# A change to a kernel

A Trainium2 kernel in raw Bass. Each change is traced through the code before it is run; then its result is given, and at the end why.

## The inputs

From the reference program:

~~~python
kernel_name = 'mk_metaformer_d2_conv_nchw256_64aa11'
~~~

The reference program's inputs, by name, type and shape:

~~~text
x: float32 [4, 256, 32, 32]
L0_conv_ln_g: float32 [256]
L0_conv_ln_b: float32 [256]
L0_conv_w_in: float32 [256, 1024]
L0_conv_w_conv: float32 [512, 1, 3, 3]
L0_conv_b_conv: float32 [512]
L0_conv_w_xproj: float32 [4, 48, 512]
L0_conv_w_dt: float32 [4, 512, 16]
L0_conv_b_dt: float32 [4, 512]
L0_conv_A_log: float32 [4, 512, 16]
L0_conv_Ds: float32 [4, 512]
L0_conv_onorm_g: float32 [512]
L0_conv_onorm_b: float32 [512]
L0_conv_w_out: float32 [512, 256]
L0_ffn_Wr: float32 [256, 8]
L0_ffn_br: float32 [8]
L0_ffn_W1: float32 [8, 256, 256]
L0_ffn_b1: float32 [8, 256]
L0_ffn_g1: float32 [8, 256]
L0_ffn_be1: float32 [8, 256]
L0_ffn_m1: float32 [8, 256]
L0_ffn_v1: float32 [8, 256]
L0_ffn_W2: float32 [8, 256, 256]
L0_ffn_b2: float32 [8, 256]
L0_ffn_g2: float32 [8, 256]
L0_ffn_be2: float32 [8, 256]
L0_ffn_m2: float32 [8, 256]
L0_ffn_v2: float32 [8, 256]
L0_ffn_Wo: float32 [8, 256, 256]
L0_ffn_bo: float32 [8, 256]
L1_ffn_router_w: float32 [8, 256]
L1_ffn_w1: float32 [8, 682, 256]
L1_ffn_w2: float32 [8, 256, 682]
L1_ffn_w3: float32 [8, 682, 256]
~~~

## The kernel

This version passes the check below. Parts that the changes do not touch are left out, as marked.

~~~python
import concourse.bass as bass
from concourse import mybir
from contextlib import ExitStack
F32 = mybir.dt.float32
BF16 = mybir.dt.bfloat16
ALU = mybir.AluOpType
ACT = mybir.ActivationFunctionType
AX_X = mybir.AxisListType.X
P = 128
B, C, H, W = 4, 256, 32, 32
L = H * W
DI = 2 * C
DB = DI // P
NST = 16
NE = 8
# ... lines 16 to 27 stand in the diff
        def ps(name, shape):
            return ctx.enter_context(nc.psum_tensor("fr_" + name, shape, F32))
        def sem(name):
# ... lines 31 to 327 stand in the diff
    IMG = 16
    NG = B * IMG
    NK = NG // DB
    NU = NG * NST
    TB = L // P
# ... lines 333 to 337 left out
    DT_AT, DELTA_AT, TURN_AT, XP_AT, BT_AT, TAB_AT, TAB_SPAN = 1, 6, 10, (3, 6), 12, 3, 25
    with ExitStack() as ctx:
        numbers = []
        def sb(name, shape, dt=F32):
            return ctx.enter_context(nc.sbuf_tensor("sc_" + name, shape, dt))
        def ps(name, shape):
            return ctx.enter_context(nc.psum_tensor("sc_" + name, shape, F32))
        def sem(name):
            s = ctx.enter_context(nc.semaphore("sc_" + name))
            numbers.append(s.num)
            return s
        src = sb("src", [P, SRC, L])
        yacc = sb("yacc", [P, TB, DI])
        wx = sb("wx", [P, 4, DB, ROWS])
        wdt = sb("wdt", [ROWS, 4, DI])
# ... lines 353 to 357 left out
        ident = sb("ident", [P, P])
# ... lines 359 to 372 left out
        s_w, s_yst, s_cst, s_aexp = sem("weights_in"), sem("y_stored"), sem("consts"), sem("a_exp")
        s_out, s_back = sem("half_sum_out"), sem("half_sum_turned")
# ... lines 375 to 405 left out
        def halves(ap):
            return ap.rearrange("p (h l) -> p h l", h=2)
# ... lines 408 to 597 left out
        def _(act):
# ... lines 599 to 625 left out
            def softplus(g):
                _, k, c = info(g)
                bias = bdt[:, k, c:c + 1]
# ... lines 629 to 747 left out
        def _(dve):
# ... lines 749 to 755 left out
            op.then_inc(s_cst, 1)
            def scan(U):
# ... lines 758 to 772 left out
                dve.tensor_tensor_scan(ordered(out), ordered(decay), ordered(inputs), 0.0,
                                       ALU.mult, ALU.add).then_inc(s_h, 1)
            def outputs(U):
# ... lines 776 to 779 left out
                dve.tensor_tensor(hc[:, U % HCS, :], tile("x", U), crow[:, U % CRING, :], ALU.mult).then_inc(s_hv, 1)
            def drain(g):
# ... lines 782 to 791 left out
                dve.tensor_tensor(out, yps[:], out, ALU.add).then_inc(s_drd, 1)
# ... lines 793 to 801 left out
def mix_stage(nc, ysum_d, sz_d, xu_d, on_d, wout_d, ident, wr_d, br_d, x1, tn, w0, w0t):
    CB = C // P
    TB = L // P
    VT = 2 * DB
    with ExitStack() as ctx:
        def sb(name, shape, dt=F32):
            return ctx.enter_context(nc.sbuf_tensor("mx_" + name, shape, dt))
        def ps(name, shape):
            return ctx.enter_context(nc.psum_tensor("mx_" + name, shape, F32))
        def sem(name):
            return ctx.enter_context(nc.semaphore("mx_" + name))
# ... lines 813 to 819 stand in the diff
        bsu = sb("bsu", [P, TB, 6])
        mv = sb("mv", [P, 2, TB, 2])
        sd = sb("sd", [P, 2, TB])
        rs = sb("rs", [P, 2, TB])
        ong = sb("ong", [P, DB, 2])
# ... lines 825 to 827 left out
        ones = sb("ones", [1, P])
        eps = sb("eps", [P, 1])
# ... lines 830 to 833 left out
        tps = ps("tps", [P, 2, L // 2])
        outp = ps("outp", [P, TB, C])
        tbp = ps("tbp", [P, 2, L // 2])
        s_w, s_sz, s_xu, s_cst = sem("weights_in"), sem("sz_in"), sem("xu_in"), sem("consts")
        s_y = [sem(f"y_in{k}") for k in range(2)]
        s_bst, s_mv, s_sda, s_rsa = [sem("gate_" + n) for n in ("stats", "meanvar", "dev", "rdev")]
        s_yn, s_yt, s_yb, s_yg = sem("gate_normed"), sem("gate_turned"), sem("gate_affine"), sem("gated")
        s_out, s_x1 = sem("projected"), sem("x1")
        s_bsu, s_mw, s_sdb, s_rsb, s_tnt = [sem("tok_" + n) for n in ("stats", "meanvar", "dev", "rdev", "normed")]
        s_tb, s_tn = sem("tn_turned"), sem("tn")
        s_fs, s_lg, s_sm, s_ex, s_wt = sem("feat"), sem("logits"), sem("softmax"), sem("exp"), sem("w0t_psum")
        s_w0t = sem("w0t")
        def halves(ap):
            return ap.rearrange("p (h l) -> p h l", h=2)
        def lgp(t):
            return outp[:, 0, t * NE:(t + 1) * NE]
        def part(ap, v):
# ... lines 851 to 853 left out
        def _(sp):
# ... lines 855 to 857 left out
            for dst, s in ((ong, on_d), (wout, wout_d), (wr, wr_d), (br, br_d)):
                sp.dma_start(dst[:], s).then_inc(s_w, 16)
            sp.dma_start(sz[:], sz_d[0]).then_inc(s_sz, 16)
            sp.dma_start(xu[:], xu_d[0]).then_inc(s_xu, 16)
            y_in(1)
            for i in range(1, B):
# ... lines 864 to 867 left out
                sp.dma_start(sz[:], sz_d[i]).then_inc(s_sz, 16)
                sp.wait_ge(s_out, TB * i)
                sp.dma_start(xu[:], xu_d[i]).then_inc(s_xu, 16)
        @block.tensor
        def _(pe):
            def turns(i):
                for v in range(VT):
# ... lines 875 to 878 left out
                    for t in range(TB // 2):
                        mm = pe.transpose(tps[:, v % 2, t * P:(t + 1) * P],
                                          y[:, i % 2, h * (TB // 2) + t, c * P:(c + 1) * P], ident[:])
                    mm.then_inc(s_yt, 1)
            def project(i):
                pe.wait_ge(s_xu, 16 * i + 16)
                for t in range(TB):
                    if t % (TB // 2) == 0:
                        pe.wait_ge(s_yg, VT * i + DB * (t // (TB // 2) + 1))
                    if i > 0:
                        pe.wait_ge(s_x1, TB // 2 * (i - 1) + t // 2 + 1)
# ... lines 890 to 899 stand in the diff
                    c, h = u // 2, u % 2
                    if 2 * CB * i + u >= 2:
                        pe.wait_ge(s_tn, 2 * CB * i + u - 1)
                    for t in range(TB // 2):
                        mm = pe.transpose(tbp[:, u % 2, t * P:(t + 1) * P],
                                          tnt[:, h * (TB // 2) + t, c * P:(c + 1) * P], ident[:])
                    mm.then_inc(s_tb, 1)
            pe.wait_ge(s_w, 16 * 4)
            for i in range(B):
                turns(i)
                if i > 0:
                    turn_back(i - 1)
                project(i)
            turn_back(B - 1)
            pe.wait_ge(s_cst, 2)
            pe.wait_ge(s_fs, 4)
            for t in range(TB):
# ... lines 917 to 919 left out
                mm = pe.matmul(lgp(t), ones[0:1, :], br[:], start=False, stop=True)
            mm.then_inc(s_lg, 1)
            pe.wait_ge(s_sm, 5)
            for t in range(TB):
                mm = pe.transpose(tps[0:NE, t // 4, t % 4 * P:(t % 4 + 1) * P], w0[:, t, :], ident[:])
            mm.then_inc(s_wt, 1)
        @block.scalar
        def _(act):
            def deviation(i):
                act.wait_ge(s_mv, i + 1)
                act.activation(sd[:, 0, :], mv[:, 0, :, 1], ACT.Sqrt, bias=eps[:]).then_inc(s_sda, 1)
            def affine(i):
                if i > 0:
                    act.wait_ge(s_yg, VT * i)
                for v in range(VT):
                    c = v % DB
                    act.wait_ge(s_yt, VT * i + v + 1)
                    act.activation(part(ya, v), tps[:, v % 2, :], ACT.Identity, scale=ong[:, c, 0:1],
                                   bias=ong[:, c, 1:2]).then_inc(s_yb, 1)
            def residual(i):
                for t in range(0, TB, 2):
                    act.wait_ge(s_out, TB * i + t + 2)
                    act.activation(x1[:, i * TB + t:i * TB + t + 2, :], outp[:, t:t + 2, :], ACT.Copy).then_inc(s_x1, 1)
                act.wait_ge(s_mw, i + 1)
                act.activation(sd[:, 1, :], mv[:, 1, :, 1], ACT.Sqrt, bias=eps[:]).then_inc(s_sdb, 1)
            act.wait_ge(s_cst, 2)
            act.wait_ge(s_w, 16 * 4)
# ... lines 947 to 955 left out
            act.activation(w0t[:], tps[0:NE].rearrange("p a b -> p (a b)"), ACT.Copy).then_inc(s_w0t, 1)
# ... lines 957 to 968 left out
        def _(dve):
            def stats(i):
                dve.wait_ge(s_y[i % 2], 16 * (i // 2) + 16)
                if i > 0:
                    dve.wait_ge(s_sda, i)
                for t in range(TB):
                    op = dve.bn_stats(bst[:, t, :], y[:, i % 2, t, :])
                op.then_inc(s_bst, 1)
                dve.wait_ge(s_bst, i + 1)
                for t in range(TB):
                    op = dve.bn_aggr(mv[:, 0, t, :], bst[:, t, :])
                op.then_inc(s_mv, 1)
            def normalise(i):
                dve.wait_ge(s_sda, i + 1)
                dve.reciprocal(rs[:, 0, :], sd[:, 0, :]).then_inc(s_rsa, 1)
                dve.wait_ge(s_rsa, i + 1)
                for t in range(TB):
                    dve.tensor_scalar(y[:, i % 2, t, :], y[:, i % 2, t, :], mv[:, 0, t, 0:1], rs[:, 0, t:t + 1],
                                      ALU.subtract, ALU.mult).then_inc(s_yn, 1)
# ... lines 988 to 1006 left out
            def turned(i):
                for u in range(2 * CB):
                    c, h = u // 2, u % 2
                    dve.wait_ge(s_tb, 2 * CB * i + u + 1)
                    dve.tensor_copy(tn[:, c, i * L + h * (L // 2):i * L + (h + 1) * (L // 2)],
                                    tbp[:, u % 2, :]).then_inc(s_tn, 1)
# ... lines 1013 to 1048 left out
def soft_stage(nc, w1_d, w2_d, wo_d, bn_d, bo_d, tn, x1, w0, w0t, cleared_d, x2_d):
    CB = C // P
# ... lines 1051 to 1057 left out
    with ExitStack() as ctx:
        def sb(name, shape, dt=F32):
            return ctx.enter_context(nc.sbuf_tensor("so_" + name, shape, dt))
        def ps(name, shape):
            return ctx.enter_context(nc.psum_tensor("so_" + name, shape, F32))
        def sem(name):
            return ctx.enter_context(nc.semaphore("so_" + name))
# ... lines 1065 to 1071 left out
        eps = sb("eps", [P, 1])
# ... lines 1073 to 1086 left out
        s_w, s_eps, s_bn, s_sd = sem("weights_in"), sem("eps"), sem("bn_step"), sem("bn_dev")
# ... lines 1088 to 1293 left out
    CB = C // P
    TB = L // P
    HB = TB // 2
    with ExitStack() as ctx:
        def sb(name, shape, dt=F32):
            return ctx.enter_context(nc.sbuf_tensor("dc_" + name, shape, dt))
        def ps(name, shape):
            return ctx.enter_context(nc.psum_tensor("dc_" + name, shape, F32))
        def sem(name):
            return ctx.enter_context(nc.semaphore("dc_" + name))
# ... lines 1304 to 1312 left out
        bst = sb("bst", [P, 2, TB, 6])
        mv = sb("mv", [P, 2, TB, 2])
        sd = sb("sd", [P, 2, TB])
        rs = sb("rs", [P, 2, TB])
        nm = sb("nm", [P, 2, TB])
        eps = sb("eps", [P, 2])
# ... lines 1319 to 1327 left out
        s_w, s_cst = sem("weights_in"), sem("consts")
        s_st, s_mv, s_sd, s_rs, s_nm = [[sem(f"norm{r}_{n}") for r in range(2)] for n in
                                       ("stats", "meanvar", "dev", "rdev", "shift")]
# ... lines 1331 to 1336 left out
        def turned(rows, w):
            return rows.rearrange("(h t w) c -> w h t c", h=H, w=4)[w]
# ... lines 1339 to 1343 left out
            def x_in(i):
                for w in range(4):
                    sp.dma_start(xw[w * W:(w + 1) * W, i % 2], turned(x2_d[i], w)).then_inc(s_xw[i % 2], 16)
# ... lines 1347 to 1405 left out
            def deviation(i, r):
                act.wait_ge(s_mv[r], i + 1)
                act.activation(sd[:, r, :], mv[:, r, :, 1], ACT.Sqrt, bias=eps[:, r:r + 1]).then_inc(s_sd[r], 1)
            def normalise(i):
                act.wait_ge(s_nm[0], i + 1)
                for t in range(TB):
                    if i > 0 and t % HB == 0:
                        act.wait_ge(s_wp, 2 * (i - 1) + t // HB + 1)
                    act.activation(v[:, t, :], x1[:, i * TB + t, :], ACT.Identity, scale=rs[:, 0, t:t + 1],
                                   bias=nm[:, 0, t:t + 1]).then_inc(s_v, 1)
# ... lines 1416 to 1542 left out
SLOT_TILE = 256
# ... lines 1544 to 1547 left out
    TB, FULL = TOKEN_BLOCKS, B * L // SLOT_TILE
    with ExitStack() as ctx:
        def sb(name, shape, dt=F32):
            return ctx.enter_context(nc.sbuf_tensor("di_" + name, shape, dt))
        def ps(name, shape):
            return ctx.enter_context(nc.psum_tensor("di_" + name, shape, F32))
        def sem(name):
            return ctx.enter_context(nc.semaphore("di_" + name))
        table = sb("table", [P, FULL + TILES + 1])
        upper = sb("upper", [P, P])
        ones = sb("ones", [P, P])
# ... lines 1559 to 1571 left out
        before = ps("before", [P, TB, NE])
# ... lines 1573 to 1602 left out
            def spread(ap, dim, shape):
                return ap.unsqueeze(dim).to_broadcast(shape)
# ... lines 1605 to 1646 left out
    CB = C // P
# ... lines 1648 to 1659 left out
        def sb(name, shape, dt=F32):
            return ctx.enter_context(nc.sbuf_tensor("mo_" + name, shape, dt))
        def ps(name, shape):
            return ctx.enter_context(nc.psum_tensor("mo_" + name, shape, F32))
        def sem(name):
            return ctx.enter_context(nc.semaphore("mo_" + name))
# ... lines 1666 to 1671 left out
        xt = sb("xt", [P, 2, 2, CB, SLOT_TILE], F32R)
# ... lines 1673 to 1684 left out
        s_tp, s_xhi, s_xlo, s_up, s_a1 = [sem(n) for n in ("turned", "rows_hi", "rows_lo", "up_psum", "silu")]
# ... lines 1686 to 1743 left out
            def turn(t, j, r):
                pe.wait_ge(s_xr[j], 16 * r + 16)
                wait(pe, s_xlo, t)
                for c in range(CB):
                    for h in range(NB):
                        mm = pe.transpose(tp[:, c, h * P:(h + 1) * P], xr[j][:, h, c * P:(c + 1) * P], ident[:])
                mm.then_inc(s_tp, 1)
# ... lines 1751 to 1858 left out
def combine_stage(nc, ident, x1, slots, gsel, y_d, out_d):
    CB = C // P
    TB = L // P
    QB = TB // 2
    with ExitStack() as ctx:
        def sb(name, shape, dt=F32):
            return ctx.enter_context(nc.sbuf_tensor("co_" + name, shape, dt))
        def sem(name):
            return ctx.enter_context(nc.semaphore("co_" + name))
# ... lines 1868 to 1872 left out
        s_a0, s_acc, s_tp, s_xo = [sem(n) for n in ("first", "sum", "turned", "result")]
        s_out = [sem(f"stored{k}") for k in range(2)]
# ... lines 1875 to 1877 left out
        def _(sp):
            for b in range(B):
                sp.wait_ge(s_xo, 2 * b + 2)
                sp.dma_start(out_d[b].rearrange("(c p) l -> p c l", p=P), xo[:, b % 2]).then_inc(s_out[b % 2], 16)
            for k in range(2):
                sp.wait_ge(s_out[k], 16 * B // 2)
# ... lines 1884 to 1891 left out
        def _(pe):
            for q in range(2 * B):
                if q >= 2:
                    pe.wait_ge(s_xo, q - 1)
                for j in range(QB):
                    t = QB * q + j
                    pe.wait_ge(s_acc, t + 1)
                    for c in range(CB):
                        out = tp[:, q % 2, c, j * P:(j + 1) * P]
                        pe.matmul(out, x1[:, t, c * P:(c + 1) * P], ident[:], start=True, stop=False,
                                  is_transpose=True, skip_group_check=True)
                        mm = pe.matmul(out, acc[:, t % TB, c * P:(c + 1) * P], ident[:], start=False, stop=True,
                                       is_transpose=True, skip_group_check=True)
                mm.then_inc(s_tp, 1)
        @block.scalar
        def _(act):
            for t in range(TOKEN_BLOCKS):
# ... lines 1909 to 1911 left out
                act.activation(acc0[:, t % TB, :], y[:, t, 0, :], ACT.Copy, scale=gsel[:, 0, t:t + 1]).then_inc(s_a0, 1)
        @block.vector
        def _(dve):
            def result(q):
                b, h = q // 2, q % 2
                dve.wait_ge(s_tp, q + 1)
                if b >= 2:
                    dve.wait_ge(s_out[b % 2], 16 * (b // 2))
                dst = xo[:, b % 2].rearrange("p c (h w) -> p c w h", w=W)[:, :, h * (W // 2):(h + 1) * (W // 2), :]
                dve.tensor_copy(dst, tp[:, q % 2].rearrange("p c (w h) -> p c w h", h=H)).then_inc(s_xo, 1)
            for q in range(2 * B):
                for j in range(QB):
# ... lines 1924 to 1926 left out
                    if t >= TB:
                        dve.wait_ge(s_tp, (t - TB) // QB + 1)
                    dve.scalar_tensor_tensor(out=acc[:, t % TB, :], in0=y[:, t, 1, :], scalar=gsel[:, 1, t:t + 1],
                                             in1=acc0[:, t % TB, :], op0=ALU.mult, op1=ALU.add).then_inc(s_acc, 1)
                if q > 0:
# ... lines 1932 to 1939 stand in the diff
    rows_d = nc.dram_tensor("scratch_rows", [2, 2 * NST, L], F32, kind="Internal").ap()
    used = front_stage(nc, a["x"], a["w_in"], a["ln"], a["w_conv"], a["b_conv"], a["identity"], xu_d, xc_d, sz_d)
    with nc.Block() as block:
        @block.gpsimd
        def _(pool):
            pool.sem_clear(used)
    used = scan_stage(nc, xc_d, a["w_xproj"], a["w_dt"], a["b_dt"], a["A_log"], a["Ds"], a["identity"], rows_d, turn_d, ysum_d)
    sorted_d, y_d = [nc.dram_tensor(f"scratch_{n}", [TILES * SLOT_TILE, C], F32, kind="Internal").ap()
                     for n in ("sorted", "y")]
    x2_d, g_d = [nc.dram_tensor(f"scratch_{n}", [B, L, C], F32, kind="Internal").ap() for n in ("x2", "g")]
    with ExitStack() as ctx:
        def sb(name, shape, dt=F32, within=ctx):
            return within.enter_context(nc.sbuf_tensor("keep_" + name, shape, dt))
        T = B * L
        ident = sb("identity", [P, P])
        x1 = sb("residual", [P, TOKEN_BLOCKS, C])
        s_ident = ctx.enter_context(nc.semaphore("identity_in"))
        with nc.Block() as block:
            @block.sync
            def _(sp):
                sp.dma_start(ident[:], a["identity"]).then_inc(s_ident, 16)
# ... lines 1961 to 1964 left out
        with ExitStack() as layer0:
            tn = sb("normed", [P, C // P, T], within=layer0)
# ... lines 1967 to 1981 left out
def front_layout(x, w_in, ln_g, ln_b, w_conv, b_conv):
    import numpy as np
    xl = x.reshape(B, C // P, P, L).transpose(0, 2, 1, 3)
    win = w_in.reshape(C // P, P, 2 * DI).transpose(1, 0, 2)
    lng = np.stack([ln_g, ln_b], -1).reshape(C // P, P, 2).transpose(1, 0, 2)
    wcv = w_conv.reshape(DB, P, 9).transpose(1, 0, 2)
    bcv = b_conv.reshape(DB, P).T
# ... lines 1989 to 2038 left out
def kernel(**inputs):
# ... lines 2040 to 2043 left out
    conv = {k[8:]: t for k, t in v.items() if k.startswith("L0_conv_")}
# ... lines 2045 to 2069 left out
~~~

## The check

Each version is built for the chip and then run in the instruction-level simulator with its race detector on. The run must end, and the outputs must be finite and agree with the reference within bounds. A version can fail by a data race, a semaphore race, a deadlock, NaN or inf, wrong values, a read of memory that it has not written, or a refusal by the build. The simulator fills memory that was never written with NaN and refuses most reads of bytes that still belong to an earlier tile.

## Change 1, to the kernel above

~~~diff
--- before.py
+++ after.py
@@ -16,12 +16,21 @@
 R = C // 16
 def front_stage(nc, x_d, win_d, lng_d, wconv_d, bconv_d, ident_d, xu_d, xc_d, sz_d):
     CB = C // P
+    TB = L // P
     WP = W + 2
-    FREE = 16
-    PEB = 2
-    DVB = DB - PEB
-    XC = 2 * PEB + DVB
+    QT = 4
+    VX = 2 * DB
+    PEB = [1] * (B - 1) + [2]
+    DVMAX = DB - min(PEB)
+    FIRST = 11
+    E1, E2 = 1e-6, 1e-5
     numbers = []
+    def parts_to(i):
+        return sum(2 * n for n in PEB[:i])
+    def blocks_to(i):
+        return sum(DB - n for n in PEB[:i])
+    def taps_to(i):
+        return 9 * blocks_to(i)
     with ExitStack() as ctx:
         def sb(name, shape, dt=F32):
             return ctx.enter_context(nc.sbuf_tensor("fr_" + name, shape, dt))
@@ -31,297 +40,325 @@
             s = ctx.enter_context(nc.semaphore("fr_" + name))
             numbers.append(s.num)
             return s
-        x = sb("x", [P, CB, L])
-        xm = sb("xm", [P, CB, L])
-        sq = sb("sq", [P, CB, L])
-        u = sb("u", [P, CB, L])
-        xu = sb("xu", [P, CB, L])
+        x = sb("x", [P, 2, CB, L])
+        xt = sb("xt", [P, 2, TB, C])
+        xnt = sb("xnt", [P, TB, C])
+        xut = sb("xut", [P, TB, C])
         xn = sb("xn", [P, CB, L])
-        sd = sb("sd", [P, L // P])
-        rs = sb("rs", [P, L // P])
-        dg = sb("dg", [P, L // P, P])
+        bst = sb("bst", [P, TB, 6])
+        mv = sb("mv", [P, TB, 2])
+        sd = sb("sd", [P, 2, TB])
+        rs = sb("rs", [P, 2, TB])
+        nm = sb("nm", [P, 2, TB])
+        rs1 = sb("rs1", [P, TB])
         win = sb("win", [P, CB, 2 * DI])
         lng = sb("lng", [P, CB, 2])
         wcv = sb("wcv", [P, DB, 9])
         bcv = sb("bcv", [P, DB])
         ident = sb("ident", [P, P])
-        ones = sb("ones", [P, P])
-        mean = sb("mean", [P, P])
         eps = sb("eps", [P, 2])
-        dconv = sb("dconv", [P, PEB, 9, P])
-        xpad = sb("xpad", [P, DB, H + 2, WP])
-        cacc = sb("cacc", [P, DVB, L])
-        xco = sb("xco", [P, DB, L])
+        dconv = sb("dconv", [P, max(PEB), 9, P])
+        xpad = sb("xpad", [P, 2, DB, H + 2, WP])
+        cacc = sb("cacc", [P, DVMAX, L])
+        xco = sb("xco", [P, 2, DB, L])
         xct = sb("xct", [P, DB, L])
         sz = sb("sz", [P, DB, L])
-        stp = ps("stp", [P, 2, L // 2])
-        vap = ps("vap", [P, L // P])
-        xip = ps("xip", [P, L // 2])
+        xtp = ps("xtp", [P, 2, L // 2])
+        tbp = ps("tbp", [P, L // 2])
+        xip = ps("xip", [P, 2, L // 2])
         zp = ps("zp", [P, L // 2])
         cvp = ps("cvp", [P, 2, L // 2])
-        s_w, s_x, s_cst, s_dcv = sem("weights_in"), sem("x_in"), sem("consts"), sem("taps_built")
-        s_mean, s_xm, s_sq, s_var = sem("mean"), sem("centred"), sem("squared"), sem("var")
-        s_sd, s_rs, s_dg, s_rb, s_nrm = sem("dev"), sem("rdev"), sem("rdev_diag"), sem("rdev_bcast"), sem("normed")
-        s_xu, s_xust, s_xn = sem("xu"), sem("xu_stored"), sem("xn")
-        s_pxi, s_xi, s_pz, s_z, s_szst = (sem("xin_psum"), sem("xin"), sem("z_psum"), sem("z"), sem("sz_stored"))
-        s_pad = sem("border_zeroed")
-        s_tap = sem("taps")
-        s_pcv, s_xc, s_xcst = sem("conv_psum"), sem("xc"), sem("xc_stored")
-        s_xct, s_xtst = sem("xc_turned"), sem("xc_turned_stored")
+        s_w, s_id, s_cst, s_dcv, s_pad = sem("weights_in"), sem("ident_in"), sem("consts"), sem("taps_built"), sem("border_zeroed")
+        s_x = [sem(f"x_in{k}") for k in range(2)]
+        s_xtp, s_xt, s_bst, s_mv = sem("x_turn_psum"), sem("x_turned"), sem("stats"), sem("meanvar")
+        s_sd, s_rs, s_nm = sem("dev"), sem("rdev"), sem("shift")
+        s_xnt, s_tb, s_xn = sem("normed"), sem("turn_back_psum"), sem("xn")
+        s_xu, s_xust = sem("xu"), sem("xu_stored")
+        s_pxi, s_xi, s_pz, s_z, s_szst = sem("xin_psum"), sem("xin"), sem("z_psum"), sem("z"), sem("sz_stored")
+        s_tap, s_pcv = sem("taps"), sem("conv_psum")
+        s_xcp, s_xcd, s_xct = sem("xc_by_tensor"), sem("xc_by_taps"), sem("xc_turned")
+        s_xcst, s_xtst = [sem(f"xc_stored{k}") for k in range(2)], sem("xc_turned_stored")
         def halves(ap):
             return ap.rearrange("p (h l) -> p h l", h=2)
         block = ctx.enter_context(nc.Block())
-        def rounds(eng, body):
-            body(0, True, False)
-            body(1, True, True)
-            with eng.Fori(2, B) as i:
-                body(i, True, True)
-            body(B, False, True)
         @block.sync
         def _(sp):
-            for dst, s in ((win, win_d), (lng, lng_d), (wcv, wconv_d), (bcv, bconv_d), (ident, ident_d)):
+            def x_in(i):
+                sp.dma_start(x[:, i % 2], x_d[i]).then_inc(s_x[i % 2], 16)
+            def conv_stored(i):
+                sp.wait_ge(s_xcp, parts_to(i + 1))
+                sp.wait_ge(s_xcd, blocks_to(i + 1))
+                sp.dma_start(xc_d[i, 0], xco[:, i % 2]).then_inc(s_xcst[i % 2], 16)
+            def turned_stored(i):
+                sp.wait_ge(s_xct, DB * (i + 1))
+                sp.dma_start(xc_d[i, 1], xct[:]).then_inc(s_xtst, 16)
+            sp.dma_start(ident[:], ident_d).then_inc(s_id, 16)
+            x_in(0)
+            for dst, s in ((lng, lng_d), (wcv, wconv_d), (bcv, bconv_d), (win, win_d)):
                 sp.dma_start(dst[:], s).then_inc(s_w, 16)
-            sp.dma_start(x[:], x_d[0]).then_inc(s_x, 16)
-            def body(i, front, conv):
-                if front:
-                    sp.wait_ge(s_xu, i + 1)
-                    sp.dma_start(xu_d[i], xu[:]).then_inc(s_xust, 16)
-                    if not (isinstance(i, int) and i == B - 1):
-                        nxt = i + 1
-                        sp.dma_start(x[:], x_d[nxt]).then_inc(s_x, 16)
-                if conv:
-                    sp.wait_ge(s_xc, XC * i + FREE)
-                    sp.dma_start(xc_d[i - 1, 0], xco[:]).then_inc(s_xcst, 16)
-                    sp.wait_ge(s_xct, i)
-                    sp.dma_start(xc_d[i - 1, 1], xct[:]).then_inc(s_xtst, 16)
-                if front:
-                    sp.wait_ge(s_z, 2 * DB * i + 2 * DB + FREE)
-                    sp.dma_start(sz_d[i], sz[:]).then_inc(s_szst, 16)
-            body(0, True, False)
-            with sp.Fori(1, B - 1) as i:
-                body(i, True, True)
-            body(B - 1, True, True)
-            body(B, False, True)
+            x_in(1)
+            for i in range(B):
+                if i >= 2:
+                    turned_stored(i - 2)
+                if i + 2 < B:
+                    sp.wait_ge(s_xtp, QT * (i + 1))
+                    x_in(i + 2)
+                sp.wait_ge(s_xu, TB * (i + 1))
+                sp.dma_start(xu_d[i], xut[:]).then_inc(s_xust, 16)
+                sp.wait_ge(s_z, VX * (i + 1))
+                sp.dma_start(sz_d[i], sz[:]).then_inc(s_szst, 16)
+                if i >= 1:
+                    conv_stored(i - 1)
+            turned_stored(B - 2)
+            conv_stored(B - 1)
+            turned_stored(B - 1)
             sp.wait_ge(s_xust, 16 * B)
-            sp.wait_ge(s_xcst, 16 * B)
+            for k in range(2):
+                sp.wait_ge(s_xcst[k], 16 * B // 2)
             sp.wait_ge(s_xtst, 16 * B)
             sp.wait_ge(s_szst, 16 * B)
         @block.tensor
         def _(pe):
-            def means(i, r, t):
-                for h in range(2):
+            def turn(i, q):
+                n = QT * i + q
+                pe.wait_ge(s_x[i % 2], 16 * (i // 2 + 1))
+                if n >= 2:
+                    pe.wait_ge(s_xt, n - 1)
+                for t in range(2):
                     for c in range(CB):
-                        mm = pe.matmul(stp[:, h, :], mean[:], halves(t[:, c, :])[:, h, :],
-                                       start=(c == 0), stop=(c == CB - 1))
-                mm.then_inc(s_mean, 1)
-            def variances(i, r):
-                pe.wait_ge(s_sq, 2 * i + r + 1)
-                for t in range(L // P):
-                    for c in range(CB):
-                        mm = pe.matmul(vap[:, t:t + 1], sq[:, c, t * P:(t + 1) * P], mean[:, 0:1],
-                                       start=(c == 0), stop=(c == CB - 1))
-                mm.then_inc(s_var, 1)
-            def spread(i, r):
-                pe.wait_ge(s_dg, 2 * i + r + 1)
-                for t in range(L // P):
-                    mm = pe.matmul(stp[:, t // 4, t % 4 * P:(t % 4 + 1) * P], ones[:], dg[:, t, :],
-                                   start=True, stop=True)
-                mm.then_inc(s_rb, 1)
-            def project(i):
-                pe.wait_ge(s_xn, 2 * i + 2)
-                for v in range(2 * DB):
-                    d, h = v // 2, v % 2
-                    pe.wait_ge(s_xi, 2 * DB * i + v + FREE)
-                    for c in range(CB):
-                        mm = pe.matmul(xip[:], win[:, c, d * P:(d + 1) * P], halves(xn[:, c, :])[:, h, :],
-                                       start=(c == 0), stop=(c == CB - 1))
-                    mm.then_inc(s_pxi, 1)
-                    pe.wait_ge(s_z, 2 * DB * i + v + FREE)
-                    for c in range(CB):
-                        mm = pe.matmul(zp[:], win[:, c, DI + d * P:DI + (d + 1) * P], halves(xn[:, c, :])[:, h, :],
-                                       start=(c == 0), stop=(c == CB - 1))
-                    mm.then_inc(s_pz, 1)
-            def convolve(i, part):
+                        mm = pe.transpose(xtp[:, q % 2, t * C + c * P:t * C + (c + 1) * P],
+                                          x[:, i % 2, c, (2 * q + t) * P:(2 * q + t + 1) * P], ident[:])
+                mm.then_inc(s_xtp, 1)
+            def turn_back(i, u):
+                h, c = u // CB, u % CB
+                pe.wait_ge(s_xnt, TB * i + TB // 2 * (h + 1))
+                if QT * i + u > 0:
+                    pe.wait_ge(s_xn, QT * i + u)
+                for j in range(TB // 2):
+                    mm = pe.transpose(tbp[:, j * P:(j + 1) * P], xnt[:, TB // 2 * h + j, c * P:(c + 1) * P], ident[:])
+                mm.then_inc(s_tb, 1)
+            def project(i, v):
+                d, h = v // 2, v % 2
+                if d == 0:
+                    pe.wait_ge(s_xn, QT * i + CB * (h + 1))
+                if VX * i + v >= 2:
+                    pe.wait_ge(s_xi, VX * i + v - 1)
+                for c in range(CB):
+                    mm = pe.matmul(xip[:, v % 2, :], win[:, c, d * P:(d + 1) * P], halves(xn[:, c, :])[:, h, :],
+                                   start=(c == 0), stop=(c == CB - 1))
+                mm.then_inc(s_pxi, 1)
+                if VX * i + v >= 1:
+                    pe.wait_ge(s_z, VX * i + v)
+                for c in range(CB):
+                    mm = pe.matmul(zp[:], win[:, c, DI + d * P:DI + (d + 1) * P], halves(xn[:, c, :])[:, h, :],
+                                   start=(c == 0), stop=(c == CB - 1))
+                mm.then_inc(s_pz, 1)
+            def convolve(i, part, taps):
                 c, h = part // 2, part % 2
-                pe.wait_ge(s_xc, XC * (i - 1) + part - 1 - (DVB if part == 0 else 0) + FREE)
-                for t in range(9):
+                n = parts_to(i) + part
+                if taps[0] == 0:
+                    pe.wait_ge(s_xi, VX * i + 2 * c + 2)
+                    if n >= 2:
+                        pe.wait_ge(s_xcp, n - 1)
+                for t in taps:
                     r0 = t // 3 + h * (H // 2)
                     mm = pe.matmul(cvp[:, h, :], dconv[:, c, t, :],
-                                   xpad[:, c, r0:r0 + H // 2, t % 3:t % 3 + W], start=(t == 0), stop=(t == 8))
-                mm.then_inc(s_pcv, 1)
-            def body(i, front, conv):
-                if front:
-                    pe.wait_ge(s_x, 16 * i + 16)
-                    means(i, 0, x)
-                if conv:
-                    pe.wait_ge(s_xi, 2 * DB * i + FREE)
-                    convolve(i, 0)
-                if front:
-                    variances(i, 0)
-                if conv:
-                    convolve(i, 1)
-                if front:
-                    spread(i, 0)
-                if conv:
-                    convolve(i, 2)
-                if front:
-                    pe.wait_ge(s_nrm, 2 * i + 1)
-                    means(i, 1, u)
-                if conv:
-                    convolve(i, 3)
-                if front:
-                    variances(i, 1)
-                    spread(i, 1)
-                    project(i)
-            pe.wait_ge(s_w, 16 * 5)
-            pe.wait_ge(s_cst, 3)
-            pe.wait_ge(s_dcv, 1)
-            rounds(pe, body)
+                                   xpad[:, i % 2, c, r0:r0 + H // 2, t % 3:t % 3 + W], start=(t == 0), stop=(t == 8))
+                if taps[-1] == 8:
+                    mm.then_inc(s_pcv, 1)
+            pe.wait_ge(s_id, 16)
+            for q in range(QT):
+                turn(0, q)
+            for u in range(2 * CB):
+                turn_back(0, u)
+            pe.wait_ge(s_w, 16 * 4)
+            for i in range(B):
+                more = i + 1 < B
+                for v in range(VX):
+                    project(i, v)
+                    if more and v < 2:
+                        turn(i + 1, 2 * v)
+                        turn(i + 1, 2 * v + 1)
+                if i == 0:
+                    pe.wait_ge(s_dcv, 1)
+                convolve(i, 0, range(9))
+                if more:
+                    turn_back(i + 1, 0)
+                    for r in range(3):
+                        convolve(i, 1, range(3 * r, 3 * r + 3))
+                        turn_back(i + 1, r + 1)
+                else:
+                    for part in range(1, 2 * PEB[i]):
+                        convolve(i, part, range(9))
         @block.scalar
         def _(act):
-            act.sem_inc(s_z, FREE)
-            act.sem_inc(s_xc, FREE)
-            def square(i, r):
-                act.wait_ge(s_xm, 2 * i + r + 1)
-                act.activation(sq[:], xm[:], ACT.Square).then_inc(s_sq, 1)
-            def deviation(i, r):
-                act.wait_ge(s_var, 2 * i + r + 1)
-                act.activation(sd[:], vap[:], ACT.Sqrt, bias=eps[:, r:r + 1]).then_inc(s_sd, 1)
-            def gate(i):
-                if not (isinstance(i, int) and i == 0):
+            def turned(i, q):
+                act.wait_ge(s_xtp, QT * i + q + 1)
+                act.activation(xt[:, i % 2, 2 * q:2 * q + 2, :], xtp[:, q % 2, :].rearrange("p (t c) -> p t c", c=C),
+                               ACT.Copy).then_inc(s_xt, 1)
+            def deviation(i):
+                act.wait_ge(s_mv, i + 1)
+                act.activation(sd[:, 0, :], mv[:, :, 1], ACT.Sqrt, bias=eps[:, 0:1])
+                act.activation(sd[:, 1, :], mv[:, :, 1], ACT.Sqrt, bias=eps[:, 1:2], scale=1.0 + E2).then_inc(s_sd, 1)
+            def normalise(i, lo, hi):
+                for t in range(lo, hi):
+                    if t == 0:
+                        act.wait_ge(s_nm, 2 * i + 1)
+                        if i > 0:
+                            act.wait_ge(s_tb, QT * i)
+                    act.activation(xnt[:, t, :], xt[:, i % 2, t, :], ACT.Identity, scale=rs[:, 1, t:t + 1],
+                                   bias=nm[:, 1, t:t + 1]).then_inc(s_xnt, 1)
+            def plus_normed(i):
+                act.wait_ge(s_nm, 2 * i + 2)
+                if i > 0:
+                    act.wait_ge(s_xust, 16 * i)
+                for t in range(TB):
+                    act.activation(xut[:, t, :], xt[:, i % 2, t, :], ACT.Identity, scale=rs1[:, t:t + 1],
+                                   bias=nm[:, 0, t:t + 1]).then_inc(s_xu, 1)
+            def affine(i, u):
+                h, c = u // CB, u % CB
+                act.wait_ge(s_tb, QT * i + u + 1)
+                act.activation(halves(xn[:, c, :])[:, h, :], tbp[:], ACT.Identity, scale=lng[:, c, 0:1],
+                               bias=lng[:, c, 1:2]).then_inc(s_xn, 1)
+            def gate(i, v):
+                if v == 0 and i > 0:
                     act.wait_ge(s_szst, 16 * i)
-                for v in range(2 * DB):
-                    act.wait_ge(s_pz, 2 * DB * i + v + 1)
-                    act.activation(halves(sz[:, v // 2, :])[:, v % 2, :], zp[:], ACT.Silu).then_inc(s_z, 1)
+                act.wait_ge(s_pz, VX * i + v + 1)
+                act.activation(halves(sz[:, v // 2, :])[:, v % 2, :], zp[:], ACT.Silu).then_inc(s_z, 1)
             def conv_out(i, part):
                 c, h = part // 2, part % 2
-                if part == 0 and not (isinstance(i, int) and i == 1):
-                    act.wait_ge(s_xcst, 16 * (i - 1))
-                    act.wait_ge(s_xct, i - 1)
-                act.wait_ge(s_pcv, 2 * PEB * (i - 1) + part + 1)
-                act.activation(halves(xco[:, c, :])[:, h, :], cvp[:, h, :], ACT.Silu,
-                               bias=bcv[:, c:c + 1]).then_inc(s_xc, 1)
+                if part == 0 and i >= 2:
+                    act.wait_ge(s_xcst[i % 2], 16 * (i // 2))
+                    act.wait_ge(s_xct, DB * (i - 1))
+                act.wait_ge(s_pcv, parts_to(i) + part + 1)
+                act.activation(halves(xco[:, i % 2, c, :])[:, h, :], cvp[:, h, :], ACT.Silu,
+                               bias=bcv[:, c:c + 1]).then_inc(s_xcp, 1)
             def taps_out(i):
-                for k in range(DVB):
-                    c = PEB + k
-                    act.wait_ge(s_tap, 9 * DVB * (i - 1) + 8 * DVB + k + 1)
-                    act.activation(xco[:, c, :], cacc[:, k, :], ACT.Silu, bias=bcv[:, c:c + 1]).then_inc(s_xc, 1)
-            def turn(i):
-                act.wait_ge(s_xc, XC * i + FREE)
-                if not (isinstance(i, int) and i == 1):
-                    act.wait_ge(s_xtst, 16 * (i - 1))
-                for c in range(DB):
-                    op = act.activation(xct[:, c, :].rearrange("p (w h) -> p w h", h=H),
-                                        xco[:, c, :].rearrange("p (h w) -> p w h", w=W), ACT.Copy)
-                op.then_inc(s_xct, 1)
-            def body(i, front, conv):
-                if front:
-                    square(i, 0)
-                if conv:
-                    conv_out(i, 0)
-                if front:
-                    deviation(i, 0)
-                if conv:
+                nb = DB - PEB[i]
+                for k in range(nb):
+                    c = PEB[i] + k
+                    act.wait_ge(s_tap, taps_to(i) + 8 * nb + k + 1)
+                    act.activation(xco[:, i % 2, c, :], cacc[:, k, :], ACT.Silu, bias=bcv[:, c:c + 1]).then_inc(s_xcd, 1)
+            def turn_out(i, c):
+                if c == 0:
+                    act.wait_ge(s_xcp, parts_to(i + 1))
+                    if i > 0:
+                        act.wait_ge(s_xtst, 16 * i)
+                if c == PEB[i]:
+                    act.wait_ge(s_xcd, blocks_to(i + 1))
+                act.activation(xct[:, c, :].rearrange("p (w h) -> p w h", h=H),
+                               xco[:, i % 2, c, :].rearrange("p (h w) -> p w h", w=W), ACT.Copy).then_inc(s_xct, 1)
+            act.wait_ge(s_cst, 1)
+            for q in range(QT):
+                turned(0, q)
+            deviation(0)
+            normalise(0, 0, TB)
+            act.wait_ge(s_w, 16 * 4)
+            for u in range(2 * CB):
+                affine(0, u)
+            plus_normed(0)
+            for i in range(B):
+                more = i + 1 < B
+                for v in range(VX):
+                    gate(i, v)
+                    if more and v < 2:
+                        turned(i + 1, 2 * v)
+                        turned(i + 1, 2 * v + 1)
+                    if more and v == 3:
+                        deviation(i + 1)
+                    if i >= 2 and v < DB:
+                        turn_out(i - 2, v)
+                    if more and v >= 5:
+                        normalise(i + 1, 3 * (v - 5), min(TB, 3 * (v - 4)))
+                if i > 0:
+                    taps_out(i - 1)
+                if more:
+                    plus_normed(i + 1)
+                conv_out(i, 0)
+                if more:
+                    for u in range(2 * CB):
+                        affine(i + 1, u)
                     conv_out(i, 1)
-                    conv_out(i, 2)
-                if front:
-                    square(i, 1)
-                if conv:
-                    conv_out(i, 3)
-                if front:
-                    deviation(i, 1)
-                if conv:
-                    taps_out(i)
-                if front:
-                    gate(i)
-                if conv:
-                    turn(i)
-            act.wait_ge(s_w, 16 * 5)
-            act.wait_ge(s_cst, 3)
-            rounds(act, body)
+            for c in range(DB):
+                turn_out(B - 2, c)
+            for part in range(1, 2 * PEB[B - 1]):
+                conv_out(B - 1, part)
+            taps_out(B - 1)
+            for c in range(DB):
+                turn_out(B - 1, c)
         @block.gpsimd
         def _(pool):
-            pool.memset(ones[:], 1.0).then_inc(s_cst, 1)
-            pool.memset(mean[:], 1.0 / C).then_inc(s_cst, 1)
-            pool.memset(eps[:, 0:1], 1e-6)
-            pool.memset(eps[:, 1:2], 1e-5).then_inc(s_cst, 1)
-            def body(i):
-                if not isinstance(i, int):
-                    pool.wait_ge(s_xust, 16 * i)
-                pool.wait_ge(s_nrm, 2 * i + 1)
-                pool.tensor_tensor(xu[:], x[:], u[:], ALU.add).then_inc(s_xu, 1)
-            body(0)
-            with pool.Fori(1, B) as i:
-                body(i)
+            pool.memset(eps[:, 0:1], E1)
+            pool.memset(eps[:, 1:2], E1 * E2).then_inc(s_cst, 1)
+            for k in range(2):
+                pool.memset(xpad[:, k], 0.0).then_inc(s_pad, 1)
         @block.vector
         def _(dve):
-            dve.sem_inc(s_xi, FREE)
-            def centre(i, r, t):
-                dve.wait_ge(s_mean, 2 * i + r + 1)
-                for c in range(CB):
-                    op = dve.tensor_tensor(halves(xm[:, c, :]), halves(t[:, c, :]), stp[:], ALU.subtract)
-                op.then_inc(s_xm, 1)
-            def rdev(i, r):
-                dve.wait_ge(s_sd, 2 * i + r + 1)
+            def stats(i):
+                for t in range(TB):
+                    if t % 2 == 0:
+                        dve.wait_ge(s_xt, QT * i + t // 2 + 1)
+                    op = dve.bn_stats(bst[:, t, :], xt[:, i % 2, t, :])
+                op.then_inc(s_bst, 1)
+                dve.wait_ge(s_bst, i + 1)
+                if i > 0:
+                    dve.wait_ge(s_sd, i)
+                for t in range(TB):
+                    op = dve.bn_aggr(mv[:, t, :], bst[:, t, :])
+                op.then_inc(s_mv, 1)
+            def scales(i):
+                dve.wait_ge(s_sd, i + 1)
+                if i > 0:
+                    dve.wait_ge(s_xnt, TB * i)
+                    dve.wait_ge(s_xu, TB * i)
                 dve.reciprocal(rs[:], sd[:]).then_inc(s_rs, 1)
-                dve.wait_ge(s_rs, 2 * i + r + 1)
-                for t in range(L // P):
-                    op = dve.tensor_scalar(dg[:, t, :], ident[:], rs[:, t:t + 1], None, ALU.mult)
-                op.then_inc(s_dg, 1)
-            def scale(i, r, t):
-                dve.wait_ge(s_rb, 2 * i + r + 1)
-                for c in range(CB):
-                    op = dve.tensor_tensor(halves(t[:, c, :]), halves(xm[:, c, :]), stp[:], ALU.mult)
-                op.then_inc(s_nrm, 1)
+                dve.wait_ge(s_rs, i + 1)
+                dve.scalar_tensor_tensor(out=nm[:], in0=mv[:, :, 0].unsqueeze(1).to_broadcast([P, 2, TB]), scalar=-1.0,
+                                         in1=rs[:], op0=ALU.mult, op1=ALU.mult).then_inc(s_nm, 1)
+                dve.tensor_scalar(rs1[:], rs[:, 0, :], 1.0, None, ALU.add).then_inc(s_nm, 1)
             def taps(i, lo, hi):
-                for t in range(lo, hi):
-                    for k in range(DVB):
-                        shifted = xpad[:, PEB + k, t // 3:t // 3 + H, t % 3:t % 3 + W]
-                        sums = cacc[:, k, :].rearrange("p (a b) -> p a b", b=W)
-                        tap = wcv[:, PEB + k, t:t + 1]
-                        if t == 0:
-                            if k == 0:
-                                dve.wait_ge(s_xi, 2 * DB * i + FREE)
-                                dve.wait_ge(s_xc, XC * (i - 1) + FREE)
-                            op = dve.tensor_scalar(sums, shifted, tap, None, ALU.mult)
-                        else:
-                            dve.wait_ge(s_tap, 9 * DVB * (i - 1) + DVB * (t - 1) + k + 1)
-                            op = dve.scalar_tensor_tensor(out=sums, in0=shifted, scalar=tap, in1=sums,
-                                                          op0=ALU.mult, op1=ALU.add)
-                        op.then_inc(s_tap, 1)
-            def body(i, front, conv):
-                if not front:
-                    taps(i, 0, 9)
-                    return
-                centre(i, 0, x)
-                if conv:
-                    taps(i, 0, 3)
-                rdev(i, 0)
-                scale(i, 0, u)
-                if conv:
-                    taps(i, 3, 4)
-                centre(i, 1, u)
-                if conv:
-                    taps(i, 4, 9)
-                rdev(i, 1)
-                scale(i, 1, xn)
-                dve.wait_ge(s_nrm, 2 * i + 2)
-                for c in range(CB):
-                    dve.tensor_scalar(xn[:, c, :], xn[:, c, :], lng[:, c, 0:1], lng[:, c, 1:2],
-                                      ALU.mult, ALU.add).then_inc(s_xn, 1)
-                for v in range(2 * DB):
-                    d, h = v // 2, v % 2
-                    dve.wait_ge(s_pxi, 2 * DB * i + v + 1)
-                    dve.tensor_copy(xpad[:, d, 1 + h * (H // 2):1 + (h + 1) * (H // 2), 1:1 + W],
-                                    xip[:].rearrange("p (a b) -> p a b", b=W)).then_inc(s_xi, 1)
-            dve.memset(xpad[:], 0.0).then_inc(s_pad, 1)
-            dve.wait_ge(s_w, 16 * 5)
-            for c in range(PEB):
+                nb = DB - PEB[i]
+                for n in range(lo, min(hi, 9 * nb)):
+                    t, k = n // nb, n % nb
+                    shifted = xpad[:, i % 2, PEB[i] + k, t // 3:t // 3 + H, t % 3:t % 3 + W]
+                    sums = cacc[:, k, :].rearrange("p (a b) -> p a b", b=W)
+                    tap = wcv[:, PEB[i] + k, t:t + 1]
+                    if t == 0:
+                        if k == 0:
+                            dve.wait_ge(s_xi, VX * (i + 1))
+                        if i > 0:
+                            dve.wait_ge(s_xcd, min(blocks_to(i), blocks_to(i - 1) + k + 1))
+                        op = dve.tensor_scalar(sums, shifted, tap, None, ALU.mult)
+                    else:
+                        dve.wait_ge(s_tap, taps_to(i) + nb * (t - 1) + k + 1)
+                        op = dve.scalar_tensor_tensor(out=sums, in0=shifted, scalar=tap, in1=sums,
+                                                      op0=ALU.mult, op1=ALU.add)
+                    op.then_inc(s_tap, 1)
+            def xin(i, v):
+                d, h = v // 2, v % 2
+                dve.wait_ge(s_pxi, VX * i + v + 1)
+                dve.tensor_copy(xpad[:, i % 2, d, 1 + h * (H // 2):1 + (h + 1) * (H // 2), 1:1 + W],
+                                xip[:, v % 2, :].rearrange("p (a b) -> p a b", b=W)).then_inc(s_xi, 1)
+            stats(0)
+            scales(0)
+            dve.wait_ge(s_w, 16 * 4)
+            dve.wait_ge(s_id, 16)
+            for c in range(max(PEB)):
                 for t in range(9):
                     op = dve.tensor_scalar(dconv[:, c, t, :], ident[:], wcv[:, c, t:t + 1], None, ALU.mult)
             op.then_inc(s_dcv, 1)
-            dve.wait_ge(s_pad, 1)
-            rounds(dve, body)
+            dve.wait_ge(s_pad, 2)
+            for i in range(B):
+                more = i + 1 < B
+                for v in range(VX):
+                    xin(i, v)
+                    if more and v == 2:
+                        stats(i + 1)
+                    if more and v == 4:
+                        scales(i + 1)
+                    if i > 0:
+                        taps(i - 1, FIRST + 2 * v, FIRST + 2 * v + 2)
+                taps(i, 0, FIRST if more else 9 * DB)
     return range(min(numbers), max(numbers) + 1)
 def scan_stage(nc, xc_d, wx_d, wdt_d, bdt_d, alog_d, ds_d, ident_d, rows_d, turn_d, ysum_d):
     KORDER = (0, 2, 1, 3)
@@ -813,7 +850,7 @@
         y = sb("y", [P, 2, TB, DI])
         ya = sb("ya", [P, DB, L])
         sz = sb("sz", [P, DB, L])
-        xu = sb("xu", [P, CB, L])
+        xu = sb("xu", [P, TB, C])
         yg = sb("yg", [P, DB, L])
         tnt = sb("tnt", [P, TB, C])
         bst = sb("bst", [P, TB, 6])
@@ -890,10 +927,8 @@
                     for k in range(DB):
                         pe.matmul(outp[:, t, :], yg[:, k, t * P:(t + 1) * P], wout[:, k, :],
                                   start=(k == 0), stop=False, skip_group_check=True)
-                    for c in range(CB):
-                        mm = pe.matmul(outp[:, t, c * P:(c + 1) * P], xu[:, c, t * P:(t + 1) * P], ident[:],
-                                       start=False, stop=True, is_transpose=True, skip_group_check=True)
-                    mm.then_inc(s_out, 1)
+                    pe.matmul(outp[:, t, :], ident[:], xu[:, t, :], start=False, stop=True,
+                              skip_group_check=True).then_inc(s_out, 1)
             def turn_back(i):
                 pe.wait_ge(s_tnt, TB * (i + 1))
                 for u in range(2 * CB):
@@ -1932,8 +1967,8 @@
                     result(q - 1)
             result(2 * B - 1)
 def whole_program(nc, a, out_d):
-    xu_d, sz_d = [nc.dram_tensor(f"scratch_{n}", [B, P, k, L], F32, kind="Internal").ap()
-                  for n, k in (("xu", C // P), ("sz", DB))]
+    xu_d = nc.dram_tensor("scratch_xu", [B, P, L // P, C], F32, kind="Internal").ap()
+    sz_d = nc.dram_tensor("scratch_sz", [B, P, DB, L], F32, kind="Internal").ap()
     xc_d = nc.dram_tensor("scratch_xc", [B, 2, P, DB, L], F32, kind="Internal").ap()
     ysum_d = nc.dram_tensor("scratch_ysum", [B, L, DI], F32, kind="Internal").ap()
     turn_d = nc.dram_tensor("scratch_turn", [L, DI], F32, kind="Internal").ap()
~~~

### Trace

1. Hunks in order.
   - Front constants: `PEB` becomes the list [1,1,1,2], with `QT`=4, `VX`=8, `FIRST`=11 and `DVMAX`=3.
   - Front buffers: `x`, `xt`, `xpad` and `xco` gain two slots. `xnt`, `xut`, `bst`, `mv`, `nm` and `rs1` are new. PSUM is now `xtp`, `tbp`, `xip`, `zp`, `cvp`. Semaphores are renamed.
   - Sync, tensor, scalar, gpsimd and vector bodies are rewritten, and the `Fori` loops are gone.
   - Mix: `xu` is [P,TB,C], and its transposes become one identity matmul per block.
   - `xu_d` becomes [B,P,L//P,C].

2. Space. In PSUM, `xtp` takes 2 banks, `tbp` 1, `xip` 2, `zp` 1 and `cvp` 2, which makes exactly 8. In SBUF: x 16384, xt 16384, xnt+xut+xn 24576, win 8192, dconv 9216, xpad 2·4·34·34·4=36992, cacc 12288, xco 32768, xct 16384, sz 16384, ident 512, small ones about 700. The sum is near 190.8 KB against about 208 KiB (212992 bytes), so it fits.

3. Arithmetic. The old code gave u=(x-m)/sqrt(v+1e-6), stored x+u, then normalised u with eps 1e-5. The variance of u is v/(v+E1), so the combined factor is 1/sqrt(v(1+E2)+E1·E2). `deviation` uses `scale=1.0 + E2` and `eps[:, 1:2]`=`E1 * E2`. `nm` = -m·rs for both rows. `xut` = x·(rs0+1)+nm0 = x+u. The algebra agrees.

4. Turn in. `turn(i,q)` puts token blocks 2q and 2q+1 at columns t·256+c·128 of bank q%2. `turned` reads (t c) with c=256, the same layout. Reuse with n=4i+q waits `s_xt` ≥ n-1, which is evacuation n-2 of the same bank. For n=2 that is 1. `x_in(i + 2)` waits `s_xtp` ≥ 4(i+1), so the slot has been read. `s_x[k]` has one DMA in flight: x_in(2) follows turn(0), and turn(0) waited for x_in(0).

5. Statistics. `bn_stats` waits `s_xt`, `bn_aggr` waits `s_bst`, and the reciprocal result is followed by a wait on `s_rs`. Can `stats(i+1)` overwrite `mv` under the `nm` operation, which has no direct wait? `stats(1)` follows `xin(0,2)`, whose `s_pxi` depends on `s_xn`, then `s_tb`, `s_xnt` and `s_nm` ≥ 1. That chain orders it. ScalarE's read of `mv` is closed by `dve.wait_ge(s_sd, i)`. Rewriting `rs`, `nm` and `rs1` waits `s_xnt` and `s_xu` ≥ 8i, all of the previous readers. `sd` is rewritten only after `s_mv`, which DVE posts after it passed `s_rs`. The broadcast operand has shape [P,2,TB], with an immediate -1.0.

6. ScalarE re-reading its own `xt`: `s_nm` ≥ 2i+1 implies DVE saw every `s_xt` of i. Rewriting slot i%2 in `turned(i+2)` comes after `deviation(i)` saw `s_mv`, so the DVE reads are done.

7. Turn back. `tbp` is a single bank: PE waits `s_xn` ≥ 4i+u, and ScalarE waits `s_tb` ≥ 4i+u+1. u=0,1 are half 0, and `project` with v=0 waits 4i+2, v=1 waits 4i+4. Rewriting `xn` for i+1 needs `s_tb` from turn_back(i+1,·), issued after every project(i); the Trainium skill's TensorE page says matmuls complete in program order. `xnt` is rewritten after `s_tb` ≥ 4i. The normalise pieces at v=5,6,7 are 0-3, 3-6, 6-8, covering 8.

8. Projection. `xip` alternates with `s_xi` ≥ 8i+v-1, and `zp` waits `s_z` ≥ 8i+v. Both name the previous reader of that bank. `sz` waits `s_szst` ≥ 16i.

9. Convolution by PE. parts_to = 0,2,4,6,10. Part n uses bank n%2 and waits `s_xcp` ≥ n-1. For i=3, part 2 (n=8) waits 7, which conv_out(3,0) supplies, and part 3 waits 8, from conv_out(3,1). The split group runs taps 0-2, 3-5, 6-8 with start only at t=0; the interleaved transposes target `tbp`, another bank, so its bits survive. `s_xi` ≥ 8i+2c+2 covers both halves of block c. `dconv` is built for c=0,1.

10. Convolution by DVE. nb=3 gives 27 taps: 0-10 first, then 11+2v up to 26 at v=7. For i=3, nb=2, so `min(hi, 9 * nb)` is 18. blocks_to = 0,3,6,9,11. The `cacc` rewrite waits blocks_to(i-1)+k+1: for i=1, 1,2,3; for i=3, 7,8. Each follows ScalarE's read of that k. `s_tap` counts t-major, and taps_out waits 8nb+k+1 past the base, which is t=8 of block k.

11. `xpad` slots. The borders come from the pool memsets, and DVE waits `s_pad` ≥ 2 before any `xin`. xin(i+2) overwrites the slot read by convolve(i): its `s_pxi` comes from a project issued after convolve(i). taps(i) ends on DVE during iteration i+1.

12. Outputs. `xco` slot i%2 for i≥2 waits `s_xcst[i%2]` ≥ 16(i//2) and `s_xct` ≥ 4(i-1). For i=3 these are 16 and 8; turn_out(1) ran in the gate loop of i=3. `xct` waits `s_xtst` ≥ 16i. Each store semaphore has one DMA in flight because the next producer waits on it. Final totals: `s_xcst` 32 each, the other three 64.

13. Does the queue order close a cycle? In iteration 0, PE does project 0, turns, project 1, turns; ScalarE does gate 0, turned 0-1, gate 1, turned 2-3. turn(1,2) needs `s_xt` ≥ 5, given after gate 0. DVE reaches stats(1) after xin 2; ScalarE's deviation(1) follows gate 3, and project 3 needs only xi 2 and z 3. DVE's scales(1) follows xin 4, and project 4 needs gate 3 only. normalise at v=5 then has `s_nm`. No cycle there.

14. SP against ScalarE in i=2. SP's turned_stored(0) needs `s_xct` 4, given in gate loop 2. xu(2) was produced by plus_normed(2) in ScalarE iteration 1. plus_normed(3) needs `s_xust` 48, available after SP passes turned_stored(0). conv_stored(1) needs `s_xcd` 6 from taps_out(1) of the same iteration. At the tail turn_out(2) needs `s_xtst` 32, from turned_stored(1) at SP i=3, fed by gate loop 3; turn_out(3) needs 48 from turned_stored(2). All resolve.

15. Mix. `pe.matmul(outp[:, t, :], ident[:], xu[:, t, :]` gives ident.T @ xu, the token-major block, matching `xut`. It has start=False after k=0..3 on the same columns, so it adds. Two t share a bank, but t finishes before t+1 starts. The `xu` reload still waits `s_out` ≥ TB·i, and `s_out` is still one per t. The DRAM shape [P,8,256] matches both ends.

16. The riskiest new access is the rewrite of two-slot `xco` and `xpad` while stores and taps lag by an iteration. The lines `act.wait_ge(s_xcst[i % 2], 16 * (i // 2))` and `act.wait_ge(s_xct, DB * (i - 1))` close the first, and `s_pxi` order closes the second. No fault was found, so a pass is forecast.

Verdict before the run: it passes the check (chance of passing: 88 in 100).

### Result

The version passed the check. It also gave the right result on a Trainium2 chip.

## Why change 1 passed

A near version failed with a semaphore race:

~~~text
SemaphoreRace: SP (I-91) increments semaphore 129:fr_xc_stored from 32 to 48 and is not ordered after Activation (I-874)'s wait for it >= 32, which can be met by SP (I-82) (incremented it to 32) and also by this update: on hardware the wait may pass after either.
~~~

From that version to this one:

~~~diff
--- before.py
+++ after.py
@@ -78,5 +78,5 @@
         s_tap, s_pcv = sem("taps"), sem("conv_psum")
         s_xcp, s_xcd, s_xct = sem("xc_by_tensor"), sem("xc_by_taps"), sem("xc_turned")
-        s_xcst, s_xtst = sem("xc_stored"), sem("xc_turned_stored")
+        s_xcst, s_xtst = [sem(f"xc_stored{k}") for k in range(2)], sem("xc_turned_stored")
         def halves(ap):
             return ap.rearrange("p (h l) -> p h l", h=2)
@@ -89,5 +89,5 @@
                 sp.wait_ge(s_xcp, parts_to(i + 1))
                 sp.wait_ge(s_xcd, blocks_to(i + 1))
-                sp.dma_start(xc_d[i, 0], xco[:, i % 2]).then_inc(s_xcst, 16)
+                sp.dma_start(xc_d[i, 0], xco[:, i % 2]).then_inc(s_xcst[i % 2], 16)
             def turned_stored(i):
                 sp.wait_ge(s_xct, DB * (i + 1))
@@ -114,5 +114,6 @@
             turned_stored(B - 1)
             sp.wait_ge(s_xust, 16 * B)
-            sp.wait_ge(s_xcst, 16 * B)
+            for k in range(2):
+                sp.wait_ge(s_xcst[k], 16 * B // 2)
             sp.wait_ge(s_xtst, 16 * B)
             sp.wait_ge(s_szst, 16 * B)
@@ -228,5 +229,5 @@
                 c, h = part // 2, part % 2
                 if part == 0 and i >= 2:
-                    act.wait_ge(s_xcst, 16 * (i - 1))
+                    act.wait_ge(s_xcst[i % 2], 16 * (i // 2))
                     act.wait_ge(s_xct, DB * (i - 1))
                 act.wait_ge(s_pcv, parts_to(i) + part + 1)
~~~

The closest place is reuse of the two-slot `xco` while its stores lag. In the near version both slots' stores raised one `s_xcst`, and `conv_out(3, 0)` waited for 16·(3-1) = 32. `conv_stored(2)` itself waits only for `s_xcp` ≥ 6 and `s_xcd` ≥ 9. Those come from `conv_out(2, 1)` and from `taps_out(2)`, which ScalarE runs before `conv_out(3, 0)`. SP can therefore issue the store that takes the count from 32 to 48 before that wait is met, which is what the message states.

The rule comes from the message and from the Trainium skill's page on DMA. Two DMAs in flight on one semaphore can mix their partial increments, so ≥ 32 need not mean that store 1 has landed.

Here `.then_inc(s_xcst[i % 2], 16)` and `act.wait_ge(s_xcst[i % 2], 16 * (i // 2))` separate the slots. For i=3 the wait is `s_xcst[1]` ≥ 16. The only later increment of that semaphore is `conv_stored(3)`, which needs `s_xcp` ≥ 10. ScalarE posts that count after passing the wait. For i=2 the same holds on `s_xcst[0]`, whose next store needs `s_xcp` ≥ 6.

The near version on a chip: not run.

The trace in hindsight. Step 12 decided it: "Each store semaphore has one DMA in flight because the next producer waits on it" is the property that the near version lacked, and its values 16 and 8 for i=3 recount correctly. It did not spell out that `conv_stored(2)` can overtake the wait of `conv_out(3, 0)`.

Step 13 has a false detail: "project 4 needs gate 3 only". `project(0, 4)` waits for `s_z` ≥ 4 and also for `s_xi` ≥ 3. `xin(0, 2)` supplies that count before `stats(1)`, so no cycle follows. Step 1 also lists `xt` among the buffers that gain two slots, but the old code had no `xt`: it is a new buffer, and nothing later in the trace depends on that.

The pass bears out the queue-order walk of steps 13 and 14 and the variance algebra of step 3. No step rested on left-out lines.

To carry over. When a change double-buffers a tile that is stored by DMA, check whether the next slot's store can be issued before the wait on the earlier slot's store is passed. If it can, and it is not ordered after the earlier store's completion either, a shared semaphore is ambiguous, and one semaphore per slot is safe when each slot's next store follows the wait.
